# A change to a kernel

A Trainium2 kernel in raw Bass. Each change is traced through the code before it is run; then its result is given, and at the end why.

## The inputs

From the reference program:

~~~python
kernel_name = 'mk_prb_d1_jaxref_r8_866db7'
~~~

The reference program's inputs, by name, type and shape:

~~~text
L0_attn_x: float32 [8, 512, 128]
L0_attn_w_qkv: float32 [128, 3072]
L0_attn_w_out: float32 [1024, 128]
L0_attn_b_out: float32 [128]
L0_attn_logit_scale: float32 [16, 1, 1]
L0_ffn_Wqkv: float32 [6, 128, 3072]
L0_ffn_q_scale: float32 [6, 64]
L0_ffn_k_scale: float32 [6, 64]
L0_ffn_Wo: float32 [6, 1024, 128]
L0_ffn_ln_g: float32 [6, 128]
L0_ffn_ln_b: float32 [6, 128]
L0_ffn_W1: float32 [6, 128, 682]
L0_ffn_b1: float32 [6, 682]
L0_ffn_W2: float32 [6, 341, 128]
L0_ffn_b2: float32 [6, 128]
~~~

## The kernel

This version passes the check below. Parts that the changes do not touch are left out, as marked.

~~~python
from contextlib import ExitStack
import numpy as np
import concourse.bass as bass
from concourse import mybir
P = 128
ALU = mybir.AluOpType
ACT = mybir.ActivationFunctionType
F32 = mybir.dt.float32
I32 = mybir.dt.int32
BF16 = mybir.dt.bfloat16
X = mybir.AxisListType.X
DIM = 128
H, DH = 16, 64
PAIRS = H // 2
INNER = H * DH
WIN = 32
KEYS = 2 * WIN
SEQ = 512
NU = SEQ // P
NW = P // WIN
QK_SCALE = 8.0
MAX_LOG_SCALE = float(np.log(1.0 / 0.01))
NORM_FLOOR = 1e-24
EPS = 1e-5
FH = int(DIM * 4 * 2 / 3)
CH = [P, P, FH - 2 * P]
NC = len(CH)
ONES_ROW = 96
NEG = -1e30
RS = 11
RS_POOL = 12
TILES = H * NU
def build(nc, x_in, consts, a_logit, a_bout, a_wqk, a_wv, a_wo, l_wqk, l_wv, l_wo, l_scale, l_w1, l_w2, l_small, out):
    NB = x_in.shape[0]
    L = l_w1.shape[0]
    NBLK = NB * NU
    x_dram = x_in.rearrange("b (k p) d -> p (b k) d", p=P)
    out_dram = out.rearrange("b (k p) d -> b p k d", p=P)
    with ExitStack() as ctx:
        def sb(name, shape, dt=F32):
            return ctx.enter_context(nc.sbuf_tensor(name, shape, dt))
        credits = {}
        def sem(name, credit=0):
            s = ctx.enter_context(nc.semaphore(name))
            credits[name] = (s, credit)
            return s
        def at(name, n):
            return n + credits[name][1]
# ... lines 49 to 51 left out
        xsT = sb("xsT", [P, WIN + SEQ + 1])
        xdup = sb("xdup", [P, NW, 2, KEYS])
        xw = sb("xw", [P, NU, NW, DIM])
        qk = sb("qk", [P, 2 * INNER])
        sq = sb("sq", [P, 2 * INNER])
        t12 = sb("t12", [P, 4 * INNER])
# ... lines 58 to 74 left out
        onesd = sb("onesd", [P, P])
        ss = sb("ss", [P, 2 * H])
        c15 = sb("c15", [P, 2 * H])
        rn = sb("rn", [P, 2 * H])
        rt = sb("rt", [P, 2 * H])
# ... lines 80 to 84 left out
        st = sb("st", [P, NU, 6])
        agg = sb("agg", [P, NU, 2])
# ... lines 87 to 94 left out
        anm = sb("anm", [P, 4])
        aden = sb("aden", [P, 4])
        ardn = sb("ardn", [P, 4])
        w1 = sb("w1", [P, 2 * FH])
        w1s = sb("w1s", [P, 2 * FH])
        w2 = sb("w2", [P, NC, DIM])
        sm = sb("sm", [P, 2 + 2 * NC])
        b1s = sb("b1s", [P, 2 * NC])
        fh = sb("fh", [P, 2, NC, SEQ])
        ident = cst[:, 0:P]
# ... lines 105 to 114 left out
        qkA, sqA = (qk[:], t1), (sq[:], t2)
        qnA = (qn[:], xw[:].rearrange("p u w d -> p (u w d)"))
        xnT = xsT[:, WIN:WIN + SEQ]
        fin = qk[:, 0:SEQ]
        fT = qk[:, SEQ:2 * SEQ]
        fdg = qk[:, 2 * SEQ:3 * SEQ]
        fd = sq[:, 0:SEQ]
        fsq = sq[:, SEQ:2 * SEQ]
        fxn = sq[:, 2 * SEQ:3 * SEQ]
        fg = t12[:, 0:2 * SEQ].rearrange("p (s c) -> p s c", s=2)
        ps = ctx.enter_context(nc.psum_tensor("ps", [P, 8 * 512], F32))
        def bank(n, w=1):
            return ps[:, 512 * n:512 * (n + w)]
        pool0, pool1, pool2, pool3 = bank(0, 2), bank(2, 2), bank(4, 2), bank(6, 2)
# ... lines 129 to 188 left out
        l_sqq = sem("l_sqq", 1)
        l_sq = sem("l_sq", 1)
        l_ss = sem("l_ss", 1)
        l_rp = sem("l_rp", 2)
# ... lines 193 to 201 left out
        l_sub = sem("l_sub", 2)
# ... lines 203 to 213 left out
        l_x = sem("l_x", 1)
        f_w = sem("f_w")
        f_b = sem("f_b")
        f_bs = sem("f_bs")
        f_in = sem("f_in")
        f_xt = sem("f_xt", 1)
        f_T = sem("f_T")
        f_mu = sem("f_mu")
        f_d = sem("f_d")
        f_sq = sem("f_sq")
        f_var = sem("f_var")
        f_dg = sem("f_dg")
        f_bc = sem("f_bc")
        f_xn = sem("f_xn", 1)
        f_u = sem("f_u", 1)
        f_g = sem("f_g")
        f_h = sem("f_h", 2)
        f_o = sem("f_o", 2)
        f_x = sem("f_x", 2)
        s_fin = sem("s_fin")
        s_out = sem("s_out")
        def keys(odd, u):
            rows = slice(odd * DH, (odd + 1) * DH)
            return (kpad[rows].rearrange("p (a s) c -> p a s c", s=2)[:, :, odd, WIN + u * P:WIN + (u + 1) * P],
                    pool1[rows].rearrange("p (h c) -> p h c", h=PAIRS))
        def layer_blocks(eng, l, turn, after_first=None):
            g0 = l * NBLK
            for c in (-3, -2, -1):
                turn(g0, 0, c, False)
                if c == -3 and after_first:
                    after_first()
            if NB > 1:
                with eng.Fori(0, NB - 1) as b:
                    for c in range(NU):
                        turn(g0 + b * NU, b * NU, c, False)
            for c in range(NU):
                turn(g0 + (NB - 1) * NU, (NB - 1) * NU, c, True)
        def stages(c, last):
            return [c + k >= 0 and (not last or c + k < NU) for k in range(4)]
        def slot(h):
            return h % 2 * PAIRS + h // 2
        def heads(ap, n):
            return ap.rearrange("p (h d) -> p h d", h=n)
        def newton(pool, done, count, root, half, tmp):
            for step in range(RS_POOL):
                to, a, b, op = ((tmp, root, root, ALU.mult), (tmp, tmp, half, ALU.mult),
                                (tmp, c15[:], tmp, ALU.subtract), (root, root, tmp, ALU.mult))[step % 4]
                if step:
                    pool.wait_ge(done, count * RS_POOL + step)
                nc.gpsimd.tensor_tensor(to, a, b, op).then_inc(done, 1)
        def rsqrt(src, dst, tmp, calls, pre, const):
            steps = [0]
            def link(ins):
                steps[0] += 1
                ins.then_inc(s_rs, 1)
                if steps[0] < RS:
                    nc.vector.wait_ge(s_rs, calls * RS + steps[0])
            link(nc.vector.tensor_scalar(src[1], src[0], const, None, pre))
            v = src[1]
            link(nc.vector.tensor_scalar(dst.bitcast(I32), v.bitcast(I32), -0.5, float(0x5F3759DF), ALU.mult, ALU.add))
            for _ in range(3):
                link(nc.vector.scalar_tensor_tensor(out=tmp, in0=dst, scalar=-0.5, in1=dst, op0=ALU.mult, op1=ALU.mult))
                link(nc.vector.tensor_tensor(tmp, tmp, v, ALU.mult))
                link(nc.vector.scalar_tensor_tensor(out=dst, in0=tmp, scalar=1.5, in1=dst, op0=ALU.add, op1=ALU.mult))
        block = ctx.enter_context(nc.Block())
        @block.sync
        def _(sp):
            for s, credit in credits.values():
                if credit:
                    sp.sem_inc(s, credit)
            sp.dma_start(cst[:], consts[:, 0:P + 2 * KEYS]).then_inc(s_ld, 16)
            sp.dma_start(sc[:], a_logit.partition_broadcast(P)).then_inc(s_ld, 16)
            sp.dma_start(boutb[:], a_bout.partition_broadcast(P)).then_inc(s_ld, 16)
            sp.dma_start(tab[:].rearrange("p a b c d -> p (a b c d)"), consts[:, P + 2 * KEYS:]).then_inc(s_ld, 16)
            for b in range(NB):
                sp.dma_start(acc[:, b * SEQ:(b + 1) * SEQ].rearrange("p (k d) -> p k d", k=NU),
                             x_dram[:, b * NU:(b + 1) * NU, :]).then_inc(s_ld, 16)
            def attention_weights(wqk_dram, wv_dram, wo_dram):
                sp.dma_start(wqk[:], wqk_dram).then_inc(s_wa, 16)
                sp.dma_start(wv[:].rearrange("p h d -> p (h d)"), wv_dram).then_inc(s_wa, 16)
                sp.dma_start(wo[:].rearrange("p h d -> p (h d)"), wo_dram).then_inc(s_wa, 16)
            def layer_row(ap, l):
                return ap[bass.ds(l, 1)].rearrange("a p n -> (a p) n")
            def layer_attention_weights(l):
                attention_weights(layer_row(l_wqk, l), layer_row(l_wv, l), layer_row(l_wo, l))
            def ffn_weights(l):
                sp.dma_start(w1[:], layer_row(l_w1, l)).then_inc(s_wf, 16)
                sp.dma_start(w2[:].rearrange("p c d -> p (c d)"), layer_row(l_w2, l)).then_inc(s_wf, 16)
                sp.dma_start(sm[:], layer_row(l_small, l)).then_inc(s_wf, 16)
                sp.dma_start(qks[:].rearrange("p a d -> p (a d)"),
                             l_scale[bass.ds(l, 1)].rearrange("a n -> (a n)").partition_broadcast(P)).then_inc(s_wqs, 16)
            attention_weights(a_wqk, a_wv, a_wo)
            ffn_weights(0)
            sp.wait_ge(a_pj, 2 * NBLK)
            sp.wait_ge(s_m, 1)
            layer_attention_weights(0)
            if L > 1:
                with sp.Fori(1, L) as l:
                    sp.wait_ge(l_pk, l * NBLK)
                    layer_attention_weights(l)
                    sp.wait_ge(f_x, at("f_x", l * NB))
                    ffn_weights(l)
            with sp.Fori(0, NB) as b:
                sp.wait_ge(s_fin, b + 1)
                sp.dma_start(out_dram[bass.ds(b, 1)].rearrange("b p k d -> p (b k) d"),
                             x[:, bass.ds(b * SEQ, SEQ)].rearrange("p (k d) -> p k d", k=NU)).then_inc(s_out, 16)
            sp.wait_ge(s_out, 16 * NB)
        @block.gpsimd
        def _(pool):
            nc.gpsimd.memset(onesd[:], 1.0 / DIM).then_inc(s_avg, 1)
            nc.gpsimd.memset(c15[:], 1.5).then_inc(s_avg, 1)
            pool.wait_ge(s_avg, 2)
            with pool.Fori(0, NB) as b:
                pool.wait_ge(a_xn, b + 1)
                nc.gpsimd.tensor_copy(x[:, bass.ds(b * SEQ, SEQ)], xnn).then_inc(a_xcp, 1)
                for u in range(NU):
                    g = b * NU + u
                    pool.wait_ge(a_gs, g + 1)
                    newton(pool, a_rs, g, arn[:, u % 2], ass[:, u % 2], art[:, u % 2])
            pool.wait_ge(a_acc, at("a_acc", NB))
            nc.gpsimd.memset(xsT[:], 0.0).then_inc(s_zero, 1)
            nc.gpsimd.memset(kpad[:], 0.0).then_inc(s_zero, 1)
            def turn(g, lb, c, last):
                has = stages(c, last)
                if has[2]:
                    n = c + 2
                    pool.wait_ge(l_q, g + (n + 1))
                    pool.wait_ge(l_ss, at("l_ss", g + n))
                    nc.gpsimd.tensor_tensor(sq[:, 0:INNER], qk[:, 0:INNER], qk[:, 0:INNER], ALU.mult).then_inc(l_sqq, 1)
                    for i in range(2):
                        half = slice(i * INNER, (i + 1) * INNER)
                        pool.wait_ge(l_rp, at("l_rp", (g + n) * 2 + (i + 1)))
                        rotated = nc.gpsimd.tensor_tensor(t1[:, half], t1[:, half], t2[:, half], ALU.add)
                    rotated.then_inc(l_rot, 1)
                    pool.wait_ge(l_rot, g + (n + 1))
                    pool.wait_ge(l_gs, g + (n + 1))
                    newton(pool, l_rs, g + n, rn[:], ss[:], rt[:])
                if has[1]:
                    n = c + 1
                    pool.wait_ge(l_rd, g + (n + 1))
                    pool.wait_ge(l_pt, at("l_pt", g + n))
                    nc.gpsimd.tensor_tensor(heads(pn[:], H), heads(es[:], H),
                                            rden[:].unsqueeze(2).to_broadcast([P, H, KEYS]), ALU.mult).then_inc(l_p, 1)
            with pool.Fori(0, L) as l:
                layer_blocks(pool, l, turn)
        @block.scalar
        def _(act):
# ... lines 361 to 368 left out
            def copy_tokens(b):
                act.wait_ge(a_xt, b + 1)
                act.activation(xnT, ps_x, ACT.Copy).then_inc(a_xtsb, 1)
# ... lines 372 to 416 left out
            def windows(u):
                a = xsT[:, u * P:u * P + KEYS]
                return bass.AP(a.tensor, a.offset, [list(a.ap[0]), [WIN, NW], [1, KEYS]])
            def copy_y(count, odd, done_y, copied, src):
                act.wait_ge(done_y, count)
                act.activation(y[:].rearrange("p (a s) (w q) -> p s w a q", s=2, w=NW)[:, odd],
                               src.rearrange("p (w a q) -> p w a q", w=NW, a=PAIRS), ACT.Copy).then_inc(copied, 1)
            def turn(g, lb, c, last):
# ... lines 425 to 453 left out
                if has[2]:
                    n = c + 2
                    act.wait_ge(l_xw, g + (n + 1))
                    act.activation(xw[:, n % NU].rearrange("p w d -> p (w d)"), ps_x, ACT.Copy).then_inc(l_xwsb, 1)
                if has[2]:
                    n = c + 2
                    act.wait_ge(l_k, g + (n + 1))
                    act.wait_ge(l_ss, at("l_ss", g + n))
                    act.activation(sq[:, INNER:2 * INNER], qk[:, INNER:2 * INNER], ACT.Square).then_inc(l_sq, 1)
                if has[0]:
                    copy_y(g + (c + 1), 0, l_y0, l_y0sb, pool2)
                if has[3]:
# ... lines 466 to 469 left out
                    act.activation(xsT[DH:P, WIN + 1 + u * P:WIN + 1 + (u + 1) * P], ps_x[DH:P, 0:P],
                                   ACT.Copy).then_inc(l_xsT, 1)
                    act.wait_ge(l_xsT, g + (n + 1))
                    for twice in range(2):
# ... lines 474 to 477 left out
                if has[1]:
                    n = c + 1
                    act.wait_ge(l_sub, at("l_sub", g + (n + 1)))
                    act.activation(es[:], es[:], ACT.Exp, scale=QK_SCALE).then_inc(l_e, 1)
            def ffn_in(n, b):
                act.wait_ge(f_xt, at("f_xt", n))
                act.activation(fin, x[:, bass.ds(b * SEQ, SEQ)], ACT.Copy).then_inc(f_in, 1)
            def ffn_copy(n):
                act.wait_ge(f_xt, at("f_xt", n + 1))
                act.activation(fT[0:DH, :], bank(0)[0:DH, :], ACT.Copy)
                act.activation(fT[DH:P, 1:SEQ], bank(0)[DH:P, 0:SEQ - 1], ACT.Copy).then_inc(f_T, 1)
            def ffn_square(n):
                act.wait_ge(f_d, n + 1)
                act.activation(fsq, fd, ACT.Square).then_inc(f_sq, 1)
            def ffn_gelu(n, c):
                act.wait_ge(f_u, at("f_u", n * NC + (c + 1)))
                act.wait_ge(f_h, at("f_h", n * NC + (c - 1)))
                act.activation(fg[0:CH[c], c % 2], bank((5, 7, 5)[c])[0:CH[c], :], ACT.Gelu,
                               bias=b1s[0:CH[c], NC + c:NC + c + 1]).then_inc(f_g, 1)
            act.wait_ge(s_zero, 2)
            act.wait_ge(a_xcp, at("a_xcp", NB))
            with act.Fori(0, L) as l:
                act.wait_ge(f_x, at("f_x", l * NB))
                layer_blocks(act, l, turn)
                act.wait_ge(l_rp, at("l_rp", (l + 1) * NBLK * 2))
                act.wait_ge(l_sqq, at("l_sqq", (l + 1) * NBLK))
                act.wait_ge(l_x, at("l_x", l * NBLK + NU))
                ffn_in(l * NB, 0)
                act.wait_ge(f_xt, at("f_xt", l * NB + 1))
                act.activation(fT[DH:P, 0:1], xsT[DH:P, 0:1], ACT.Copy)
                ffn_copy(l * NB)
                act.wait_ge(l_x, at("l_x", (l + 1) * NBLK))
                ffn_in(l * NB + 1, 1)
                ffn_square(l * NB)
                ffn_copy(l * NB + 1)
                ffn_in(l * NB + 2, 2)
                act.wait_ge(f_bs, l + 1)
                def ffn_turn(n, b, ahead):
                    ffn_gelu(n, 0)
                    if ahead >= 1:
                        ffn_square(n + 1)
                    ffn_gelu(n, 1)
                    ffn_gelu(n, 2)
                    if ahead >= 2:
                        ffn_copy(n + 2)
                    if ahead >= 3:
                        ffn_in(n + 3, b + 3)
                with act.Fori(0, NB - 3) as b:
                    ffn_turn(l * NB + b, b, 3)
                for ahead in (2, 1, 0):
                    ffn_turn(l * NB + (NB - 1 - ahead), NB - 1 - ahead, ahead)
        @block.vector
        def _(dve):
            def fold(n):
                dve.wait_ge(s_m, n + 1)
                nc.vector.tensor_copy(mh[:].rearrange("p h d -> p (h d)"), bank(2, 4)).then_inc(s_msb, 1)
            dve.wait_ge(s_ld, 16 * (4 + NB))
            nc.vector.tensor_scalar(sc[:], sc[:], MAX_LOG_SCALE, None, ALU.min).then_inc(s_sc, 1)
            nc.vector.memset(fh[DH:P, :, NC - 1], 0.0).then_inc(s_row, 1)
            dve.wait_ge(s_row, 1)
            nc.vector.memset(fh[ONES_ROW:ONES_ROW + 1, :, NC - 1], 1.0).then_inc(s_row, 1)
            fold(0)
            dve.wait_ge(s_sc, 2)
            with dve.Fori(0, NB) as b:
                for u in range(NU):
                    if u == 0:
                        dve.wait_ge(a_mvc, at("a_mvc", b))
                    stat = nc.vector.bn_stats(st[:, u], acc[:, bass.ds(b * SEQ + u * P, P)])
                stat.then_inc(a_st, 1)
                dve.wait_ge(a_st, b + 1)
                nc.vector.memset(rt[:, 0:NU], 0.0)
                for u in range(NU):
                    stat = nc.vector.bn_aggr(agg[:, u], st[:, u])
                stat.then_inc(a_mv, 1)
                dve.wait_ge(a_mv, at("a_mv", b + 1))
                nc.vector.tensor_copy(mv[:, bass.ds(b * NU, NU)], agg[:]).then_inc(a_mvc, 1)
            dve.wait_ge(a_mvc, at("a_mvc", NB))
            rsqrt((mv[:, :, 1], av[:]), rstd[:], artmp[:], 0, ALU.add, EPS)
            dve.wait_ge(s_rs, RS)
            def normalize_tokens(b):
                tokens = acc[:, bass.ds(b * SEQ, SEQ)]
                dve.wait_ge(a_xcp, at("a_xcp", b))
                nc.vector.tensor_tensor(heads(xnn, NU), heads(tokens, NU),
                                        mv[:, bass.ds(b * NU, NU), 0:1].to_broadcast([P, NU, DIM]), ALU.subtract).then_inc(a_dev, 1)
                dve.wait_ge(a_dev, b + 1)
                nc.vector.tensor_tensor(heads(xnn, NU), heads(xnn, NU),
                                        rstd[:, bass.ds(b * NU, NU)].unsqueeze(2).to_broadcast([P, NU, DIM]),
                                        ALU.mult).then_inc(a_xn, 1)
            def attend(b, more):
                tokens = acc[:, bass.ds(b * SEQ, SEQ)]
                def norms(u):
                    g = b * NU + u
                    half = ass[:, u % 2]
                    dve.wait_ge(a_sq, g + 1)
                    nc.vector.tensor_reduce(half, heads(sqA[u % 2], 2 * H), X, ALU.add).then_inc(a_ss, 1)
                    dve.wait_ge(a_ss, g + 1)
                    nc.vector.tensor_scalar(half, half, NORM_FLOOR, 0.5, ALU.max, ALU.mult).then_inc(a_fl, 1)
                    dve.wait_ge(a_fl, g + 1)
                    nc.vector.tensor_scalar(arn[:, u % 2].bitcast(I32), half.bitcast(I32), -0.5,
                                            float(0x5F3759DF - (1 << 22)), ALU.mult, ALU.add).then_inc(a_gs, 1)
                def normalize(u):
                    g, v = b * NU + u, u % 2
                    dve.wait_ge(a_rs, (g + 1) * RS_POOL)
                    dve.wait_ge(a_t, at("a_t", (g - 1) * 2))
                    nc.vector.tensor_tensor(heads(qnA[v], 2 * H), heads(qkA[v], 2 * H),
                                            arn[:, v].unsqueeze(2).to_broadcast([P, 2 * H, DH]), ALU.mult).then_inc(a_qn, 1)
# ... lines 584 to 614 left out
            FIRST = 1
            def scale_tables(l):
                dve.wait_ge(s_wqs, (l + 1) * 16)
                nc.vector.tensor_tensor(tabl[:, 0].rearrange("p b c d -> p b (c d)"), tab[:, 0].rearrange("p b c d -> p b (c d)"),
                                        qks[:].rearrange("p c d -> p (c d)").unsqueeze(1).to_broadcast([P, NU, 2 * DH]),
                                        ALU.mult)
                for lo, hi in ((0, DH // 2), (DH // 2, 0)):
                    t = nc.vector.tensor_tensor(tabl[:, 1, :, :, lo:lo + DH // 2], tab[:, 1, :, :, lo:lo + DH // 2],
                                                qks[:, :, hi:hi + DH // 2].unsqueeze(1).to_broadcast([P, NU, 2, DH // 2]),
                                                ALU.mult)
                t.then_inc(s_tab, 1)
                dve.wait_ge(s_tab, l + 1)
            def turn(g, lb, c, last):
                has = stages(c, last)
                def odd_keys(n):
                    dve.wait_ge(l_tk, at("l_tk", g + (n + 1)))
                    nc.vector.tensor_copy(*keys(1, n % NU)).then_inc(l_kT2, 1)
# ... lines 632 to 666 left out
                if has[1]:
                    n = c + 1
                    dve.wait_ge(l_e, g + (n + 1))
                    nc.vector.tensor_reduce(den[:], heads(es[:], H), X, ALU.add).then_inc(l_den, 1)
                    dve.wait_ge(l_den, g + (n + 1))
                    nc.vector.reciprocal(rden[:], den[:]).then_inc(l_rd, 1)
                if has[0]:
                    n = c
                    dve.wait_ge(l_o, at("l_o", g + (n + 1)))
                    xb = x[:, bass.ds((lb + n) * DIM, DIM)]
                    nc.vector.tensor_tensor(xb, xb, ps_out[:, 0:DIM], ALU.add).then_inc(l_x, 1)
                if has[2]:
                    n = c + 2
                    dve.wait_ge(l_rs, (g + (n + 1)) * RS_POOL)
                    dve.wait_ge(l_tk, at("l_tk", g + n))
                    nc.vector.tensor_tensor(heads(qn[:], 2 * H), heads(t1, 2 * H),
                                            rn[:].unsqueeze(2).to_broadcast([P, 2 * H, DH]), ALU.mult).then_inc(l_qn, 1)
            def ffn_bias(l):
                dve.wait_ge(s_wf, (l + 1) * 48)
                nc.vector.tensor_scalar(w1s[:], w1[:], sm[:, 0:1], None, ALU.mult).then_inc(f_w, 1)
                dve.wait_ge(f_b, l + 1)
                for half in range(2):
                    c0 = half * NC
                    nc.vector.tensor_tensor(b1s[:, c0:c0 + NC - 1], sm[:, 2 + c0:1 + c0 + NC], bank(1)[:, c0:c0 + NC - 1], ALU.add)
                    last = nc.vector.tensor_tensor(b1s[0:CH[-1], c0 + NC - 1:c0 + NC], sm[0:CH[-1], 1 + c0 + NC:2 + c0 + NC],
                                                   bank(1)[0:CH[-1], c0 + NC - 1:c0 + NC], ALU.add)
                last.then_inc(f_bs, 1)
                dve.wait_ge(f_bs, l + 1)
            def ffn_deviation(n):
                dve.wait_ge(f_mu, n + 1)
                dve.wait_ge(f_xn, at("f_xn", n))
                nc.vector.tensor_tensor(fd, fT, bank(1), ALU.subtract).then_inc(f_d, 1)
            def ffn_rstd(n):
                dve.wait_ge(f_var, n + 1)
                rsqrt((bank(2)[:, 0:NU], ss[:, 0:NU]), rn[:, 0:NU], rt[:, 0:NU], n + FIRST, ALU.add, EPS)
                dve.wait_ge(s_rs, (n + (FIRST + 1)) * RS)
                for k in range(NU):
                    dg = nc.vector.tensor_scalar(fdg[:, k * P:(k + 1) * P], ident, rn[:, k:k + 1], float(DIM),
                                                 ALU.mult, ALU.mult)
                dg.then_inc(f_dg, 1)
            def ffn_norm(n):
                dve.wait_ge(f_bc, n + 1)
                dve.wait_ge(f_u, at("f_u", n * NC))
                nc.vector.tensor_tensor(fxn, fd, bank(3), ALU.mult).then_inc(f_xn, 1)
            def ffn_gate(n, parity, c):
                dve.wait_ge(f_g, n * NC + (c + 1))
                if c == 0:
                    dve.wait_ge(f_o, at("f_o", n - 1))
                nc.vector.scalar_tensor_tensor(out=fh[0:CH[c], parity, c], in0=bank((4, 6, 4)[c])[0:CH[c], :],
                                               scalar=b1s[0:CH[c], c:c + 1], in1=fg[0:CH[c], c % 2],
                                               op0=ALU.add, op1=ALU.mult).then_inc(f_h, 1)
            def ffn_add(n, b):
                dve.wait_ge(f_o, at("f_o", n + 1))
                xb = x[:, bass.ds(b * SEQ, SEQ)]
                nc.vector.tensor_tensor(xb, xb, bank(6), ALU.add).then_inc(f_x, 1)
            with dve.Fori(0, L) as l:
                fold(l + 1)
                scale_tables(l)
                layer_blocks(dve, l, turn)
                n0 = l * NB
                ffn_bias(l)
                ffn_deviation(n0)
                ffn_rstd(n0)
                ffn_norm(n0)
                def ffn_turn(b, parity, first=False, last=False):
                    n = l * NB + b
                    if not last:
                        ffn_deviation(n + 1)
                    ffn_gate(n, parity, 0)
                    ffn_gate(n, parity, 1)
                    if not last:
                        ffn_rstd(n + 1)
                    ffn_gate(n, parity, 2)
                    if not last:
                        ffn_norm(n + 1)
                    if not first:
                        ffn_add(n - 1, b - 1)
                ffn_turn(0, 0, first=True)
                with dve.Fori(0, NB // 2 - 1) as pair:
# ... lines 746 to 748 left out
                ffn_add(l * NB + (NB - 1), NB - 1)
            dve.wait_ge(f_x, at("f_x", L * NB))
            with dve.Fori(0, NB) as b:
                xb = x[:, bass.ds(b * SEQ, SEQ)]
                nc.vector.tensor_tensor(xb, xb, acc[:, bass.ds(b * SEQ, SEQ)], ALU.add).then_inc(s_fin, 1)
        @block.tensor
        def _(pe):
            def fold(n):
                pe.wait_ge(s_wa, (n + 1) * 48)
                for h in range(H):
                    rows = slice(h % 2 * DH, (h % 2 + 1) * DH)
                    to = slot(h)
                    m = nc.tensor.matmul(bank(2 + to // 4)[:, to % 4 * DIM:(to % 4 + 1) * DIM], wv[rows, h // 2], wo[rows, h // 2],
                                         start=True, stop=True)
                m.then_inc(s_m, 1)
            def project(src, i, pool):
                for s in range(2):
                    m = nc.tensor.matmul(pool[:, s * 512:(s + 1) * 512], src,
                                         wqk[:, i * INNER + s * 512:i * INNER + (s + 1) * 512], start=True, stop=True)
                return m
            def transposes(i, pool, src):
                for a in range(PAIRS):
                    t = nc.tensor.transpose(pool[:, a * P:(a + 1) * P], src[:, i * INNER + a * P:i * INNER + (a + 1) * P], ident)
                return t
# ... lines 773 to 778 left out
            def transpose_tokens(b):
                pe.wait_ge(a_xn, b + 1)
                for u in range(NU):
                    t = nc.tensor.transpose(ps_x[:, u * P:(u + 1) * P], xnn[:, u * P:(u + 1) * P], ident)
                t.then_inc(a_xt, 1)
# ... lines 784 to 798 left out
                def scores(n):
                    h, qb = n // NU, n % NU
                    rows = slice(h % 2 * DH, (h % 2 + 1) * DH)
                    if n >= 3:
                        pe.wait_ge(a_e, b * TILES + (n - 2))
                    nc.tensor.matmul(bank(sbank[n % 3]), qTA[rows, h // 2, qb * P:(qb + 1) * P], kTA[rows, h // 2, :],
                                     start=True, stop=True).then_inc(a_s, 1)
# ... lines 806 to 841 left out
            def turn(g, lb, c, last):
# ... lines 843 to 915 left out
                if has[0]:
                    n = c
                    pe.wait_ge(l_y0sb, at("l_y0sb", g + (n + 1)))
                    pe.wait_ge(l_x, at("l_x", g + n))
                    for odd in range(2):
                        if odd:
# ... lines 922 to 925 left out
            def windows_times(odd, n, pool):
                rows = slice(odd * KEYS, (odd + 1) * KEYS)
                for w in range(NW):
                    m = nc.tensor.matmul(pool[:, w * PAIRS * WIN:(w + 1) * PAIRS * WIN], xw[rows, n % NU, w],
                                         pT[rows, :, w * WIN:(w + 1) * WIN], start=True, stop=True)
                return m
            def ffn_transpose(n):
                pe.wait_ge(f_in, n + 1)
                for k in range(NU):
                    t = nc.tensor.transpose(bank(0)[:, k * P:(k + 1) * P], fin[:, k * P:(k + 1) * P], ident)
                t.then_inc(f_xt, 1)
            def ffn_mean(n):
                pe.wait_ge(f_T, n + 1)
                nc.tensor.matmul(bank(1), onesd[:], fT, start=True, stop=True).then_inc(f_mu, 1)
            def ffn_variance(n):
                pe.wait_ge(f_sq, n + 1)
                for k in range(NU):
                    m = nc.tensor.matmul(bank(2)[:, k:k + 1], fsq[:, k * P:(k + 1) * P], onesd[:, 0:1], start=True, stop=True)
                m.then_inc(f_var, 1)
            def ffn_spread(n):
                pe.wait_ge(f_dg, n + 1)
                nc.tensor.matmul(bank(3), onesd[:], fdg, start=True, stop=True).then_inc(f_bc, 1)
            def ffn_up(n, c):
                if c == 0:
                    pe.wait_ge(f_xn, at("f_xn", n + 1))
                elif c == 1:
                    pe.wait_ge(f_x, at("f_x", n - 1))
                else:
                    pe.wait_ge(f_h, at("f_h", n * NC + 1))
                for half in range(2):
                    m = nc.tensor.matmul(bank((4, 6, 4)[c] + half)[0:CH[c], :],
                                         w1s[:, half * FH + c * P:half * FH + c * P + CH[c]], fxn, start=True, stop=True)
                m.then_inc(f_u, 1)
            def ffn_down(n, parity, done):
                pe.wait_ge(f_h, at("f_h", done))
                for k in range(NU):
                    for c in range(NC):
                        rows = P if c < NC - 1 else ONES_ROW + 1
                        m = nc.tensor.matmul(bank(6)[:, k * DIM:(k + 1) * DIM], fh[0:rows, parity, c, k * P:(k + 1) * P],
                                             w2[0:rows, c], start=(c == 0), stop=(c == NC - 1))
                m.then_inc(f_o, 1)
            with pe.Fori(0, L) as l:
                fold(l + 1)
                layer_blocks(pe, l, turn, after_first=lambda: pe.wait_ge(s_msb, l + 2))
                pe.wait_ge(l_sub, at("l_sub", (l + 1) * NBLK))
                ffn_transpose(l * NB)
                pe.wait_ge(l_x, at("l_x", (l + 1) * NBLK))
                pe.wait_ge(s_wf, (l + 1) * 48)
                pe.wait_ge(f_w, l + 1)
# ... lines 975 to 977 left out
                        m = nc.tensor.matmul(bank(1)[0:CH[c], col:col + 1],
                                             w1[:, half * FH + c * P:half * FH + c * P + CH[c]], sm[:, 1:2], start=True, stop=True)
                m.then_inc(f_b, 1)
                pe.wait_ge(f_bs, l + 1)
                ffn_mean(l * NB)
                ffn_transpose(l * NB + 1)
                ffn_variance(l * NB)
                ffn_spread(l * NB)
                def ffn_turn(b, parity, ahead, first=False):
                    n = l * NB + b
                    ffn_up(n, 0)
                    if ahead >= 1:
                        ffn_mean(n + 1)
                    ffn_up(n, 1)
                    if ahead >= 1:
                        ffn_variance(n + 1)
                    ffn_up(n, 2)
                    if ahead >= 2:
                        ffn_transpose(n + 2)
                    if not first:
                        ffn_down(n - 1, 1 - parity, n * NC + 2)
                    if ahead >= 1:
                        ffn_spread(n + 1)
                ffn_turn(0, 0, 2, first=True)
                with pe.Fori(0, NB // 2 - 2) as pair:
                    ffn_turn(pair * 2 + 1, 1, 2)
                    ffn_turn(pair * 2 + 2, 0, 2)
                ffn_turn(NB - 3, 1, 2)
                ffn_turn(NB - 2, 0, 1)
                ffn_turn(NB - 1, 1, 0)
                pe.wait_ge(f_x, at("f_x", l * NB + (NB - 1)))
                ffn_down(l * NB + (NB - 1), 1, (l + 1) * NB * NC)
def constants():
    q = np.arange(P)[:, None]
    key = np.arange(KEYS)[None, :]
    inside = (q % WIN <= key) & (key <= q % WIN + WIN)
    first = inside & ((q >= WIN) | (key >= WIN))
    masks = [np.where(m, 0.0, NEG) for m in (first, inside)]
    half = np.arange(0, DH, 2, dtype=np.float32)
    inv_freq = (np.float32(1.0) / np.float32(10000.0) ** (half / np.float32(DH))).astype(np.float32)
    t = np.arange(SEQ, dtype=np.float32)
    freqs = t[:, None] * inv_freq[None, :]
    freqs = np.concatenate([freqs, freqs], -1)
    base = (half + np.float32(0.4 * DH)) / np.float32(1.4 * DH)
    scale = base[None, :] ** ((t - SEQ // 2) / np.float32(WIN // 2))[:, None]
    scale = np.concatenate([scale, scale], -1)
    sign = np.where(np.arange(DH) < DH // 2, -1.0, 1.0)
    cos, sin = np.cos(freqs), np.sin(freqs) * sign
    tables = np.stack([np.stack([cos * scale, cos / scale], 1), np.stack([sin * scale, sin / scale], 1)])
    tables = tables.reshape(2, NU, P, 2, DH).transpose(2, 0, 1, 3, 4).reshape(P, -1)
    return np.ascontiguousarray(np.concatenate([np.eye(P)] + masks + [tables], 1).astype(np.float32))
def pairs_of_heads(w):
    lead = w.shape[:-2]
    n = w.shape[-1]
    w = w.reshape(*lead, PAIRS, P, n)
    return np.ascontiguousarray(np.moveaxis(w, -3, -2)).reshape(*lead, P, PAIRS * n)
def kernel(**inputs):
# ... lines 1035 to 1039 left out
    L = wqkv.shape[0]
# ... lines 1041 to 1047 left out
    for half in range(2):
# ... lines 1049 to 1069 left out
    aps = {k: nc.dram_tensor(f"in_{k}", v.shape, F32, kind="ExternalInput").ap() for k, v in arrays.items()}
    out = nc.dram_tensor("out_0_dram", x_in.shape, F32, kind="ExternalOutput").ap()
# ... lines 1072 to 1075 left out
~~~

## The check

Each version is built for the chip and then run in the instruction-level simulator with its race detector on. The run must end, and the outputs must be finite and agree with the reference within bounds. A version can fail by a data race, a semaphore race, a deadlock, NaN or inf, wrong values, a read of memory that it has not written, or a refusal by the build. The simulator fills memory that was never written with NaN and refuses most reads of bytes that still belong to an earlier tile. The race detector takes semaphore waits and drains, with what follows from them, as order. Queue order serves between TensorE's matmuls and transposes, except in the row-tile case below; on another engine it does not order a compute instruction's write after an earlier compute instruction's read, whatever the distance. It also counts as data races, when nothing orders them, two engines on one PSUM bank and 32-partition quadrant, reads included; two matmuls from different row tiles of one tiling mode into one bank and quadrant; and two Pool instructions in which different Q7 cores both read or both write the same 16 partitions, the cores being counted from each operand's start partition. A wait on an engine's compute instruction covers its earlier compute instructions. Most reads of SBUF or PSUM bytes last written under another tensor's name are refused, padding included.

## Change 1, to the kernel above

~~~diff
--- before.py
+++ after.py
@@ -95,6 +95,7 @@
         anm = sb("anm", [P, 4])
         aden = sb("aden", [P, 4])
         ardn = sb("ardn", [P, 4])
+        xsh = sb("xsh", [P, NU, DIM])
         w1 = sb("w1", [P, 2 * FH])
         w1s = sb("w1s", [P, 2 * FH])
         w2 = sb("w2", [P, NC, DIM])
@@ -115,11 +116,7 @@
         qkA, sqA = (qk[:], t1), (sq[:], t2)
         qnA = (qn[:], xw[:].rearrange("p u w d -> p (u w d)"))
         xnT = xsT[:, WIN:WIN + SEQ]
-        fin = qk[:, 0:SEQ]
-        fT = qk[:, SEQ:2 * SEQ]
-        fdg = qk[:, 2 * SEQ:3 * SEQ]
-        fd = sq[:, 0:SEQ]
-        fsq = sq[:, SEQ:2 * SEQ]
+        fnt = sq[:, 0:SEQ]
         fxn = sq[:, 2 * SEQ:3 * SEQ]
         fg = t12[:, 0:2 * SEQ].rearrange("p (s c) -> p s c", s=2)
         ps = ctx.enter_context(nc.psum_tensor("ps", [P, 8 * 512], F32))
@@ -215,16 +212,13 @@
         f_w = sem("f_w")
         f_b = sem("f_b")
         f_bs = sem("f_bs")
-        f_in = sem("f_in")
-        f_xt = sem("f_xt", 1)
+        f_zero = sem("f_zero")
+        f_ld = sem("f_ld")
+        f_st = sem("f_st")
+        f_mv = sem("f_mv")
+        f_xn = sem("f_xn", 1)
+        f_xt = sem("f_xt")
         f_T = sem("f_T")
-        f_mu = sem("f_mu")
-        f_d = sem("f_d")
-        f_sq = sem("f_sq")
-        f_var = sem("f_var")
-        f_dg = sem("f_dg")
-        f_bc = sem("f_bc")
-        f_xn = sem("f_xn", 1)
         f_u = sem("f_u", 1)
         f_g = sem("f_g")
         f_h = sem("f_h", 2)
@@ -307,12 +301,23 @@
             sp.wait_ge(a_pj, 2 * NBLK)
             sp.wait_ge(s_m, 1)
             layer_attention_weights(0)
+            def shifted_tokens(l):
+                with sp.Fori(0, NB) as b:
+                    rows = x[:, bass.ds(b * SEQ, SEQ)].rearrange("p (k d) -> p k d", k=NU)
+                    sp.wait_ge(l_x, at("l_x", l * NBLK + b * NU + NU))
+                    sp.wait_ge(f_xn, at("f_xn", l * NB + b))
+                    sp.dma_start(xsh[:, :, 0:DH], rows[:, :, 0:DH]).then_inc(f_ld, 16)
+                    sp.dma_start(xsh[1:P, :, DH:DIM], rows[0:P - 1, :, DH:DIM]).then_inc(f_ld, 16)
+                    sp.dma_start(xsh[0:1, 1:NU, DH:DIM], rows[P - 1:P, 0:NU - 1, DH:DIM]).then_inc(f_ld, 16)
+            sp.wait_ge(f_zero, 1)
             if L > 1:
                 with sp.Fori(1, L) as l:
                     sp.wait_ge(l_pk, l * NBLK)
                     layer_attention_weights(l)
+                    shifted_tokens(l - 1)
                     sp.wait_ge(f_x, at("f_x", l * NB))
                     ffn_weights(l)
+            shifted_tokens(L - 1)
             with sp.Fori(0, NB) as b:
                 sp.wait_ge(s_fin, b + 1)
                 sp.dma_start(out_dram[bass.ds(b, 1)].rearrange("b p k d -> p (b k) d"),
@@ -479,53 +484,30 @@
                     n = c + 1
                     act.wait_ge(l_sub, at("l_sub", g + (n + 1)))
                     act.activation(es[:], es[:], ACT.Exp, scale=QK_SCALE).then_inc(l_e, 1)
-            def ffn_in(n, b):
-                act.wait_ge(f_xt, at("f_xt", n))
-                act.activation(fin, x[:, bass.ds(b * SEQ, SEQ)], ACT.Copy).then_inc(f_in, 1)
             def ffn_copy(n):
-                act.wait_ge(f_xt, at("f_xt", n + 1))
-                act.activation(fT[0:DH, :], bank(0)[0:DH, :], ACT.Copy)
-                act.activation(fT[DH:P, 1:SEQ], bank(0)[DH:P, 0:SEQ - 1], ACT.Copy).then_inc(f_T, 1)
-            def ffn_square(n):
-                act.wait_ge(f_d, n + 1)
-                act.activation(fsq, fd, ACT.Square).then_inc(f_sq, 1)
+                act.wait_ge(f_xt, n + 1)
+                act.activation(fxn, bank(0), ACT.Copy).then_inc(f_T, 1)
             def ffn_gelu(n, c):
                 act.wait_ge(f_u, at("f_u", n * NC + (c + 1)))
                 act.wait_ge(f_h, at("f_h", n * NC + (c - 1)))
-                act.activation(fg[0:CH[c], c % 2], bank((5, 7, 5)[c])[0:CH[c], :], ACT.Gelu,
+                act.activation(fg[0:CH[c], c % 2], bank((5, 7, 3)[c])[0:CH[c], :], ACT.Gelu,
                                bias=b1s[0:CH[c], NC + c:NC + c + 1]).then_inc(f_g, 1)
             act.wait_ge(s_zero, 2)
             act.wait_ge(a_xcp, at("a_xcp", NB))
             with act.Fori(0, L) as l:
                 act.wait_ge(f_x, at("f_x", l * NB))
                 layer_blocks(act, l, turn)
-                act.wait_ge(l_rp, at("l_rp", (l + 1) * NBLK * 2))
-                act.wait_ge(l_sqq, at("l_sqq", (l + 1) * NBLK))
-                act.wait_ge(l_x, at("l_x", l * NBLK + NU))
-                ffn_in(l * NB, 0)
-                act.wait_ge(f_xt, at("f_xt", l * NB + 1))
-                act.activation(fT[DH:P, 0:1], xsT[DH:P, 0:1], ACT.Copy)
                 ffn_copy(l * NB)
-                act.wait_ge(l_x, at("l_x", (l + 1) * NBLK))
-                ffn_in(l * NB + 1, 1)
-                ffn_square(l * NB)
-                ffn_copy(l * NB + 1)
-                ffn_in(l * NB + 2, 2)
                 act.wait_ge(f_bs, l + 1)
-                def ffn_turn(n, b, ahead):
+                def ffn_turn(n, more):
                     ffn_gelu(n, 0)
-                    if ahead >= 1:
-                        ffn_square(n + 1)
                     ffn_gelu(n, 1)
                     ffn_gelu(n, 2)
-                    if ahead >= 2:
-                        ffn_copy(n + 2)
-                    if ahead >= 3:
-                        ffn_in(n + 3, b + 3)
-                with act.Fori(0, NB - 3) as b:
-                    ffn_turn(l * NB + b, b, 3)
-                for ahead in (2, 1, 0):
-                    ffn_turn(l * NB + (NB - 1 - ahead), NB - 1 - ahead, ahead)
+                    if more:
+                        ffn_copy(n + 1)
+                with act.Fori(0, NB - 1) as b:
+                    ffn_turn(l * NB + b, True)
+                ffn_turn(l * NB + (NB - 1), False)
         @block.vector
         def _(dve):
             def fold(n):
@@ -533,6 +515,7 @@
                 nc.vector.tensor_copy(mh[:].rearrange("p h d -> p (h d)"), bank(2, 4)).then_inc(s_msb, 1)
             dve.wait_ge(s_ld, 16 * (4 + NB))
             nc.vector.tensor_scalar(sc[:], sc[:], MAX_LOG_SCALE, None, ALU.min).then_inc(s_sc, 1)
+            nc.vector.memset(xsh[0:1, 0, DH:DIM], 0.0).then_inc(f_zero, 1)
             nc.vector.memset(fh[DH:P, :, NC - 1], 0.0).then_inc(s_row, 1)
             dve.wait_ge(s_row, 1)
             nc.vector.memset(fh[ONES_ROW:ONES_ROW + 1, :, NC - 1], 1.0).then_inc(s_row, 1)
@@ -692,53 +675,46 @@
                                                    bank(1)[0:CH[-1], c0 + NC - 1:c0 + NC], ALU.add)
                 last.then_inc(f_bs, 1)
                 dve.wait_ge(f_bs, l + 1)
-            def ffn_deviation(n):
-                dve.wait_ge(f_mu, n + 1)
-                dve.wait_ge(f_xn, at("f_xn", n))
-                nc.vector.tensor_tensor(fd, fT, bank(1), ALU.subtract).then_inc(f_d, 1)
-            def ffn_rstd(n):
-                dve.wait_ge(f_var, n + 1)
-                rsqrt((bank(2)[:, 0:NU], ss[:, 0:NU]), rn[:, 0:NU], rt[:, 0:NU], n + FIRST, ALU.add, EPS)
+            def ffn_norm(n):
+                dve.wait_ge(f_ld, (n + 1) * 48)
+                for k in range(NU):
+                    stat = nc.vector.bn_stats(st[:, k], xsh[:, k])
+                stat.then_inc(f_st, 1)
+                dve.wait_ge(f_st, n + 1)
+                for k in range(NU):
+                    stat = nc.vector.bn_aggr(agg[:, k], st[:, k])
+                stat.then_inc(f_mv, 1)
+                dve.wait_ge(f_mv, n + 1)
+                rsqrt((agg[:, :, 1], ss[:, 0:NU]), rn[:, 0:NU], rt[:, 0:NU], n + FIRST, ALU.add, EPS)
                 dve.wait_ge(s_rs, (n + (FIRST + 1)) * RS)
+                dve.wait_ge(f_T, n)
                 for k in range(NU):
-                    dg = nc.vector.tensor_scalar(fdg[:, k * P:(k + 1) * P], ident, rn[:, k:k + 1], float(DIM),
-                                                 ALU.mult, ALU.mult)
-                dg.then_inc(f_dg, 1)
-            def ffn_norm(n):
-                dve.wait_ge(f_bc, n + 1)
-                dve.wait_ge(f_u, at("f_u", n * NC))
-                nc.vector.tensor_tensor(fxn, fd, bank(3), ALU.mult).then_inc(f_xn, 1)
+                    norm = nc.vector.tensor_scalar(fnt[:, k * P:(k + 1) * P], xsh[:, k], agg[:, k, 0:1], rn[:, k:k + 1],
+                                                   ALU.subtract, ALU.mult)
+                norm.then_inc(f_xn, 1)
             def ffn_gate(n, parity, c):
                 dve.wait_ge(f_g, n * NC + (c + 1))
                 if c == 0:
                     dve.wait_ge(f_o, at("f_o", n - 1))
-                nc.vector.scalar_tensor_tensor(out=fh[0:CH[c], parity, c], in0=bank((4, 6, 4)[c])[0:CH[c], :],
+                nc.vector.scalar_tensor_tensor(out=fh[0:CH[c], parity, c], in0=bank((4, 6, 2)[c])[0:CH[c], :],
                                                scalar=b1s[0:CH[c], c:c + 1], in1=fg[0:CH[c], c % 2],
                                                op0=ALU.add, op1=ALU.mult).then_inc(f_h, 1)
             def ffn_add(n, b):
                 dve.wait_ge(f_o, at("f_o", n + 1))
                 xb = x[:, bass.ds(b * SEQ, SEQ)]
-                nc.vector.tensor_tensor(xb, xb, bank(6), ALU.add).then_inc(f_x, 1)
+                nc.vector.tensor_tensor(xb, xb, bank(1), ALU.add).then_inc(f_x, 1)
             with dve.Fori(0, L) as l:
                 fold(l + 1)
                 scale_tables(l)
                 layer_blocks(dve, l, turn)
-                n0 = l * NB
+                ffn_norm(l * NB)
                 ffn_bias(l)
-                ffn_deviation(n0)
-                ffn_rstd(n0)
-                ffn_norm(n0)
                 def ffn_turn(b, parity, first=False, last=False):
                     n = l * NB + b
                     if not last:
-                        ffn_deviation(n + 1)
-                    ffn_gate(n, parity, 0)
-                    ffn_gate(n, parity, 1)
-                    if not last:
-                        ffn_rstd(n + 1)
-                    ffn_gate(n, parity, 2)
-                    if not last:
                         ffn_norm(n + 1)
+                    for c in range(NC):
+                        ffn_gate(n, parity, c)
                     if not first:
                         ffn_add(n - 1, b - 1)
                 ffn_turn(0, 0, first=True)
@@ -930,45 +906,30 @@
                                          pT[rows, :, w * WIN:(w + 1) * WIN], start=True, stop=True)
                 return m
             def ffn_transpose(n):
-                pe.wait_ge(f_in, n + 1)
+                pe.wait_ge(f_xn, at("f_xn", n + 1))
                 for k in range(NU):
-                    t = nc.tensor.transpose(bank(0)[:, k * P:(k + 1) * P], fin[:, k * P:(k + 1) * P], ident)
+                    t = nc.tensor.transpose(bank(0)[:, k * P:(k + 1) * P], fnt[:, k * P:(k + 1) * P], ident)
                 t.then_inc(f_xt, 1)
-            def ffn_mean(n):
-                pe.wait_ge(f_T, n + 1)
-                nc.tensor.matmul(bank(1), onesd[:], fT, start=True, stop=True).then_inc(f_mu, 1)
-            def ffn_variance(n):
-                pe.wait_ge(f_sq, n + 1)
-                for k in range(NU):
-                    m = nc.tensor.matmul(bank(2)[:, k:k + 1], fsq[:, k * P:(k + 1) * P], onesd[:, 0:1], start=True, stop=True)
-                m.then_inc(f_var, 1)
-            def ffn_spread(n):
-                pe.wait_ge(f_dg, n + 1)
-                nc.tensor.matmul(bank(3), onesd[:], fdg, start=True, stop=True).then_inc(f_bc, 1)
             def ffn_up(n, c):
                 if c == 0:
-                    pe.wait_ge(f_xn, at("f_xn", n + 1))
-                elif c == 1:
-                    pe.wait_ge(f_x, at("f_x", n - 1))
-                else:
-                    pe.wait_ge(f_h, at("f_h", n * NC + 1))
+                    pe.wait_ge(f_T, n + 1)
+                pe.wait_ge(f_h, at("f_h", (n - 1) * NC + (c + 1)))
                 for half in range(2):
-                    m = nc.tensor.matmul(bank((4, 6, 4)[c] + half)[0:CH[c], :],
+                    m = nc.tensor.matmul(bank((4, 6, 2)[c] + half)[0:CH[c], :],
                                          w1s[:, half * FH + c * P:half * FH + c * P + CH[c]], fxn, start=True, stop=True)
                 m.then_inc(f_u, 1)
             def ffn_down(n, parity, done):
                 pe.wait_ge(f_h, at("f_h", done))
+                pe.wait_ge(f_x, at("f_x", n))
                 for k in range(NU):
                     for c in range(NC):
                         rows = P if c < NC - 1 else ONES_ROW + 1
-                        m = nc.tensor.matmul(bank(6)[:, k * DIM:(k + 1) * DIM], fh[0:rows, parity, c, k * P:(k + 1) * P],
+                        m = nc.tensor.matmul(bank(1)[:, k * DIM:(k + 1) * DIM], fh[0:rows, parity, c, k * P:(k + 1) * P],
                                              w2[0:rows, c], start=(c == 0), stop=(c == NC - 1))
                 m.then_inc(f_o, 1)
             with pe.Fori(0, L) as l:
                 fold(l + 1)
                 layer_blocks(pe, l, turn, after_first=lambda: pe.wait_ge(s_msb, l + 2))
-                pe.wait_ge(l_sub, at("l_sub", (l + 1) * NBLK))
-                ffn_transpose(l * NB)
                 pe.wait_ge(l_x, at("l_x", (l + 1) * NBLK))
                 pe.wait_ge(s_wf, (l + 1) * 48)
                 pe.wait_ge(f_w, l + 1)
@@ -978,34 +939,21 @@
                         m = nc.tensor.matmul(bank(1)[0:CH[c], col:col + 1],
                                              w1[:, half * FH + c * P:half * FH + c * P + CH[c]], sm[:, 1:2], start=True, stop=True)
                 m.then_inc(f_b, 1)
+                ffn_transpose(l * NB)
                 pe.wait_ge(f_bs, l + 1)
-                ffn_mean(l * NB)
-                ffn_transpose(l * NB + 1)
-                ffn_variance(l * NB)
-                ffn_spread(l * NB)
-                def ffn_turn(b, parity, ahead, first=False):
+                def ffn_turn(b, parity, first=False, last=False):
                     n = l * NB + b
-                    ffn_up(n, 0)
-                    if ahead >= 1:
-                        ffn_mean(n + 1)
-                    ffn_up(n, 1)
-                    if ahead >= 1:
-                        ffn_variance(n + 1)
-                    ffn_up(n, 2)
-                    if ahead >= 2:
-                        ffn_transpose(n + 2)
+                    for c in range(NC):
+                        ffn_up(n, c)
+                    if not last:
+                        ffn_transpose(n + 1)
                     if not first:
-                        ffn_down(n - 1, 1 - parity, n * NC + 2)
-                    if ahead >= 1:
-                        ffn_spread(n + 1)
-                ffn_turn(0, 0, 2, first=True)
-                with pe.Fori(0, NB // 2 - 2) as pair:
-                    ffn_turn(pair * 2 + 1, 1, 2)
-                    ffn_turn(pair * 2 + 2, 0, 2)
-                ffn_turn(NB - 3, 1, 2)
-                ffn_turn(NB - 2, 0, 1)
-                ffn_turn(NB - 1, 1, 0)
-                pe.wait_ge(f_x, at("f_x", l * NB + (NB - 1)))
+                        ffn_down(n - 1, 1 - parity, n * NC)
+                ffn_turn(0, 0, first=True)
+                with pe.Fori(0, NB // 2 - 1) as pair:
+                    ffn_turn(pair * 2 + 1, 1)
+                    ffn_turn(pair * 2 + 2, 0)
+                ffn_turn(NB - 1, 1, last=True)
                 ffn_down(l * NB + (NB - 1), 1, (l + 1) * NB * NC)
 def constants():
     q = np.arange(P)[:, None]
~~~

### Trace

1. The hunks in order.
- New SBUF tensor `xsh` [P, NU, DIM], 2 KiB per partition.
- Views `fin`, `fT`, `fdg`, `fd`, `fsq` go. `fnt` = sq[:, 0:512] comes, `fxn` stays at sq[:, 1024:1536] and `fg` stays in `t12`.
- Semaphores `f_in`, `f_mu`, `f_d`, `f_sq`, `f_var`, `f_dg`, `f_bc` go. `f_zero`, `f_ld`, `f_st`, `f_mv` come. `f_xt` loses its credit, while `f_xn` keeps 1.
- SP: `shifted_tokens`, three DMAs per block into `xsh`, 48 counts on `f_ld`.
- ACT: `ffn_copy` copies bank 0 to `fxn`. The third gelu reads bank 3. Waits on `l_rp`, `l_sqq`, `l_x` and the squares are removed.
- DVE: memset of the `xsh` corner; `ffn_norm` with bn_stats, bn_aggr, rsqrt and normalise; the third gate reads bank 2; `ffn_add` reads bank 1; `ffn_norm(n + 1)` moves ahead of all gates of n.
- PE: transposes of `fnt` to bank 0; ups on banks 4/5, 6/7, 2/3; downs in bank 1; a new turn order.

2. Does the token shift match the old one? Old: rows 64..127 of `fT` take column t-1, column 0 zero. New: partition p, block k is token 128k+p. `xsh[1:P, :, DH:DIM]` takes p-1, and `xsh[0:1, 1:NU, DH:DIM]` takes partition 127 of block k-1. The corner (0, 0) stays 0 from the memset. All bytes of `xsh` are thus written: the lower half by DMA 1, the upper by DMAs 2 and 3 and the memset. SP's `sp.wait_ge(f_zero, 1)` precedes the DMAs and `f_ld` precedes the reads, so the memset is ordered too.

3. Can the three DMAs sharing `f_ld` satisfy a wait early? The Trainium skill's DMA page warns that DMAs in flight on one semaphore can fill each other's counts. Group n issues after `f_xn` ≥ n+1 (credit 1), so norms 0..n-1 are complete and each had waited for its 48. Only one group is in flight, and `(n + 1) * 48` needs all of it. WAR on `xsh` closes by the same wait. The read of `x` waits for `l_x` at l*NBLK+4b+4. The write of that block by `ffn_add(n)` follows `ffn_norm(n)` and its `f_ld` wait.

4. Is `ffn_norm` internally ordered? bn_stats → `f_st` → bn_aggr → `f_mv` → rsqrt, whose 11 links end at `s_rs` = (n+2)*11, then the normalise. `st`, `agg` and `rn` are rewritten only behind a later self-wait, which covers earlier DVE reads. The pointer scalars `agg[:, k, 0:1]` and `rn[:, k:k + 1]` are both fp32, which the DVE page requires to match. Mean subtract then rstd multiply is the intended layer norm.

5. `fnt` and bank 0. Norm n waits `f_T` ≥ n, so copy n-1 is finished, and transpose n-1 with it. Transpose n waits `f_xn`, which comes after that, so bank 0 is free of ACT's read. `fxn`: copy n waits `f_xt` ≥ n+1. PE issued the ups of n-1 before transpose n, so their reads are covered. On entry from attention, DVE's earlier work includes the reduce over `sq`, covered by `f_xn`.

6. Up banks. Up (n, c) waits `f_h` at (n-1)*3+c+1: gate (n-1, c) done, and that gate had waited its gelu. With n=0 the values are 0, 1, 2 against credit 2, so none stalls. Bank 1: down(n) waits `f_x` at n, so add n-1 has read it; `b1s` reads are behind `f_bs`. At the next layer `fold` writes banks 2-5 after all `f_h`. The bank that the first `ps_x` transposes of a layer use lies in left-out lines; no finding rests on it.

7. `fg` has two slots, c % 2: slots 0, 1, 0 for each n. So gelu(n, 0) overwrites slot 0, last written by gelu(n-1, 2) and read by gate (n-1, 2). Which wait protects that read? Gelu's own: `act.wait_ge(f_h, at("f_h", n * NC + (c - 1)))`. For n=1, c=0 this is at 2, meaning gates (0,0) and (0,1) are done. Gate (0,2) is the third gate and is not included.

8. How did the earlier version cover it? `ffn_up(n, 0)` waited `f_xn` at n+1, and DVE ran `ffn_norm(n + 1)` after `ffn_gate(n, parity, 2)`. So `f_u` for (1,0) implied gate (0,2) complete. Does the new chain imply it? DVE turn 0 now runs `ffn_norm(1)`, then gates 0, 1, 2.

9. The chain into gelu(1, 0), value by value. It waits `f_u` at 4. PE's up(1, 0) waits `f_T` ≥ 2 and `f_h` at 1 (gate (0,0)). `f_T` 2 is ACT's own copy(1), from `f_xt` 2, from transpose(1), from `f_xn` at 2, which is norm(1), ahead of every gate of turn 0. PE turn 0 has no down, as `first=True`. The chain reaches no farther than gate (0,1).

10. Could a steady trip close it? At n=5, PE before up(5, 0) ran `ffn_down(3, ..., 4 * NC)`, which waits `f_h` at 12: gates through (3,2). Gelu(5,0) waits at 14: through (4,1). Gate (4,2) is the 15th and stays unordered. The last trip has the same form.

11. Do the accesses overlap? Gate (0,2) reads `in1=fg[0:85, 0]`; gelu(1,0) writes `fg[0:128, 0]`. Same bytes on partitions 0..84, on two engines, with no semaphore path from the read to the write. Program order on ACT does not help, since the reader is DVE. Gate (0,2) also needs `f_g` 3 from gelu(0,2), which runs just before copy(1) and gelu(1,0), so the two are close in time.

12. Slot 1: gelu(n, 1) waits at n*3, all gates of n-1, which covers gate (n-1,1). Gelu(n, 2) waits at n*3+1, covering gate (n,0). Only c=0 is open.

13. Deadlock? DVE norm(n+1) needs `f_T` n+1 and `f_ld`. ACT copy(n) precedes gelu(n, 0), and SP needs `f_xn` from norm(n). Gates follow. Gelu(n,2) waits for gate (n,0), which is behind norm(n+1), itself not needing gelu n. No cycle is visible. Layer 0's SP path waits `l_pk` at NBLK, given by the attention before the norm.

14. Weighing: the build and attention show no fault in the printed lines. The unordered pair on `fg` slot 0 exists on every schedule at n=1 and is the first fault expected. Wrong values could follow, but the race detector should report first.

Verdict before the run: it fails with a data race (chance of passing: 4 in 100).

### Result

The version failed with a data race.

~~~text
RaceCondition: Single-core race (core 0)
WRITE(t12) without proper synchronization with prior op READ(t12) which is DVE instruction #2874, but this WRITE is only synchronized with DVE instructions through #2873.
Prior Instruction I-4473 : DVE TensorScalarPtr wait:S[f_g]>=R[DVE_tmp_4470] out=[dt.float32@fh_set+1024:[[3072, 85], [1, 512]]] in=[dt.float32@ps_set+1024:[[4096, 85], [1, 512]], dt.float32@b1s_set+2:[[6, 85], [1, 1]], dt.float32@t12_set:[[4096, 85], [1, 512]]] op0=AluOpType.add reverse0=False op1=AluOpType.mult reverse1=False apply_transpose=False is_tensor_scalar_addr=False is_scalar_tensor_tensor=True is_tensor_tensor_scan=False negate_second_output=False  update:S[f_h]++1
Current Instruction I-2515 : ACT Activation wait:S[f_h]>=R[Activation_tmp_2512] out=[dt.float32@t12_set:[[4096, 128], [1, 512]]] in=[dt.float32@ps_set+2560:[[4096, 128], [1, 512]], dt.float32@b1s_set+3:[[6, 128], [1, 1]], 1, 0] func=ActivationFunctionType.Gelu  update:S[f_g]++1
~~~

## Trying a fix

Steps 7 to 11 found this. DVE #2874, I-4473, is `ffn_gate(n, parity, 2)` reading `fg` slot 0; ACT I-2515 is `ffn_gelu(n, 0)` rewriting it, synchronized only through #2873. Its own `f_h` wait needs n*NC instead of n*NC - 1.

~~~diff
--- before.py
+++ after.py
@@ -490,5 +490,5 @@
             def ffn_gelu(n, c):
                 act.wait_ge(f_u, at("f_u", n * NC + (c + 1)))
-                act.wait_ge(f_h, at("f_h", n * NC + (c - 1)))
+                act.wait_ge(f_h, at("f_h", n * NC + max(c - 1, 0)))
                 act.activation(fg[0:CH[c], c % 2], bank((5, 7, 3)[c])[0:CH[c], :], ACT.Gelu,
                                bias=b1s[0:CH[c], NC + c:NC + c + 1]).then_inc(f_g, 1)
~~~

The waits become 3n, 3n and 3n + 1, plus the credit of 2, so each slot's last reader is finished before its rewrite. Gate (n-1, 2) needs only gelu (n-1, 2), earlier on ACT, so no cycle appears. The remaining risk is at a layer's end: the last `ffn_add` now reads bank 1, and the next layer's first `ps_x` bank is not printed. That weighs less than the cure. Chance of passing: 83 in 100.

The patched version passed the check.

The run confirms the recount, though the patched version was not run on a chip. For gelu (n, 0) the new count is the least that covers slot 0's last reader, and it gives up only the overlap with gate (n-1, 2). The unchanged count of gelu (n, 1), 3n, is one more than slot 1 needs. With n taken from the gelu, the gate in the message is gate (n-1, 2), not a gate of the same n. No other printed place shows the slip. "needs only gelu (n-1, 2)" is false: `ffn_norm(n)` precedes that gate on DVE, with waits on `f_ld` and `f_T`; still no cycle.

## Why change 1 failed

By the check's rule, an access on one engine is ordered after an access on another only by semaphore waits or drains, with what follows from them. The Trainium skill's page "Trainium Architecture — The Big Picture" calls unsynchronised concurrent access to the same memory a real hazard. Before the change, the wait on `f_xn` in `ffn_up(n, 0)` carried the order, because DVE ran `ffn_norm(n)` after gate (n-1, 2); the change runs that norm ahead of all gates of turn n-1. A chip is exposed too; whether its timing corrupts data was not run.

The trace in hindsight. The forecast before the first run was right. Steps 7 to 9 decided it: step 7 counted the wait, and steps 8 and 9 showed that the moved norm breaks the old chain. Step 5 rests on left-out lines for the reduce over `sq`, and step 6 leaves the `ps_x` banks open. The patched version keeps `fnt`, `fxn`, the shared `f_ld` and the new banks unchanged, so its pass shows no fault there under the check; it proves no single reason given in those steps. The message names parity 0 but neither the value of n nor the layer.

To carry over. When a stage is moved ahead of others on one engine, list the buffers whose reuse was guarded only through that stage's semaphore, and recount the remaining wait against the slot's last reader, above all where three uses share two slots.
